# A change to a kernel

A Trainium2 kernel in raw Bass. Each change is traced through the code before it is run; then its result is given, and at the end why.

## The inputs

From the reference program:

~~~python
kernel_name = 'mk_decoder_preln_d4_seqx_r8_fec6e7'
~~~

The reference program's inputs, by name, type and shape:

~~~text
x: float32 [8, 256, 128]
ctx_1024: float32 [8, 512, 128]
mask_SxS2_bf1: bool [256, 512]
mask_BxS2_ik0: int32 [8, 512]
L0_attn_w_qkv: float32 [128, 3072]
L0_attn_w_out: float32 [1024, 128]
L0_attn_b_out: float32 [128]
L0_xattn_Wq: float32 [128, 128]
L0_xattn_bq: float32 [128]
L0_xattn_Wk: float32 [128, 128]
L0_xattn_bk: float32 [128]
L0_xattn_Wv: float32 [128, 128]
L0_xattn_bv: float32 [128]
L0_xattn_Wo: float32 [128, 128]
L0_xattn_bo: float32 [128]
L0_ffn_gate_w: float32 [8, 128]
L0_ffn_w13_weight: float32 [8, 512, 128]
L0_ffn_w2_weight: float32 [8, 128, 256]
L1_attn_Wq: float32 [128, 128]
L1_attn_bq: float32 [128]
L1_attn_Wk: float32 [128, 128]
L1_attn_bk: float32 [128]
L1_attn_Wv: float32 [128, 128]
L1_attn_bv: float32 [128]
L1_xattn_Wq: float32 [128, 128]
L1_xattn_bq: float32 [128]
L1_xattn_Wk: float32 [128, 128]
L1_xattn_bk: float32 [128]
L1_xattn_Wv: float32 [128, 128]
L1_xattn_bv: float32 [128]
L1_ffn_W_r: float32 [128, 128]
L1_ffn_W_k: float32 [128, 128]
L1_ffn_W_v: float32 [128, 128]
L1_ffn_mu_r: float32 [128]
L1_ffn_mu_k: float32 [128]
L2_attn_W_qkv: float32 [128, 384]
L2_attn_b_qkv: float32 [384]
L2_attn_W_proj: float32 [128, 128]
L2_attn_b_proj: float32 [128]
L2_xattn_Wq: float32 [128, 128]
L2_xattn_bq: float32 [128]
L2_xattn_Wk: float32 [128, 128]
L2_xattn_bk: float32 [128]
L2_xattn_Wv: float32 [128, 128]
L2_xattn_bv: float32 [128]
L2_xattn_Wo: float32 [128, 128]
L2_xattn_bo: float32 [128]
L2_ffn_clip_x: float32 [1]
L2_ffn_clip_down: float32 [1]
L2_ffn_w_gate: float32 [352, 128]
L2_ffn_w_up: float32 [352, 128]
L2_ffn_w_down: float32 [128, 352]
L3_attn_W_q: float32 [128, 128]
L3_attn_b_q: float32 [128]
L3_attn_W_k: float32 [128, 128]
L3_attn_b_k: float32 [128]
L3_attn_W_v: float32 [128, 128]
L3_attn_b_v: float32 [128]
L3_attn_W_o: float32 [128, 128]
L3_attn_b_o: float32 [128]
L3_xattn_Wq: float32 [128, 128]
L3_xattn_Wk: float32 [128, 128]
L3_xattn_Wv: float32 [128, 128]
L3_xattn_Wo: float32 [128, 128]
L3_xattn_Wg: float32 [128, 128]
L3_xattn_bg: float32 [128]
L3_ffn_qweights: int32 [6, 128, 128]
L3_ffn_scales: float32 [6, 128, 8]
L3_ffn_biases: float32 [6, 128]
L3_ffn_lora_a: float32 [6, 32, 128]
L3_ffn_lora_b: float32 [6, 128, 32]
L3_ffn_ln_gamma: float32 [3, 128]
L3_ffn_ln_beta: float32 [3, 128]
~~~

## The kernel

This version passes the check below. Parts that the changes do not touch are left out, as marked.

~~~python
from contextlib import ExitStack
import numpy as np
import concourse.bass as bass
from concourse import mybir
F32 = mybir.dt.float32
BF16 = mybir.dt.bfloat16
U8 = mybir.dt.uint8
I32 = mybir.dt.int32
ALU = mybir.AluOpType
ACT = mybir.ActivationFunctionType
X = mybir.AxisListType.X
ENG = mybir.EngineType
P = 128
B, S, SC, D = 8, 256, 512, 128
# ... lines 15 to 17 left out
H, DH = 16, 8
PAIRS = H // 2
# ... lines 20 to 31 left out
HALF = PAIRS // 2
VW = 32
XH, XDH = 16, 64
XI = XH * XDH
NE, NI = 8, 256
# ... lines 37 to 42 left out
        self.sem = ctx.enter_context(nc.semaphore(name))
        self.base = 0
    def at(self, n):
        return n + self.base
    def advance(self, n):
        self.base += n
# ... lines 49 to 54 left out
    def advance(self, **counts):
        for name, n in counts.items():
            self[name].advance(n)
# ... lines 58 to 65 left out
    c.xn = sb("xn", [P, T], F32)
# ... lines 67 to 80 left out
    c.ps = ctx.enter_context(nc.psum_tensor("ps", [P, 8, NT], F32))
    c.sig = Signals(ctx, nc)
# ... lines 83 to 101 left out
        self.c, self.at = c, start
# ... lines 103 to 130 left out
        mm = c_matmul(pe, out[:, j:j + 1], square[:, j * P:(j + 1) * P], c.mean_w[:, 0:1])
# ... lines 132 to 134 left out
        mm = c_matmul(pe, out[:, j * P:(j + 1) * P], rstd[:, j:j + 1].to_broadcast([P, P]), c.ident[:, :])
# ... lines 136 to 194 left out
    def advance(self):
        self.c.sig.advance(ln_mean=4, ln_centred=4, ln_square=4, ln_var=4, ln_std=4, ln_rstd=4, ln_spread=4, ln_scaled=4)
# ... lines 197 to 259 left out
    first = FirstLoads(c)
# ... lines 261 to 272 left out
            sp.wait_ge(g["made"].sem, g["made"].at(4))
# ... lines 274 to 300 left out
                pool.memset(c.q_stack[i][:, :, :], 1.0).then_inc(g["made"].sem, 1)
                pool.memset(c.k_stack[i][:, :, :], 1.0).then_inc(g["made"].sem, 1)
            pool.wait_ge(g["cleared"].sem, g["cleared"].at(2))
            for i in range(2):
                pool.memset(c.v_pad[i][:, :, :, DH:DH + 1], 1.0).then_inc(g["made"].sem, 1)
    norm.advance()
    g.advance(x_in0=16, x_in1=16, x_in2=16, x_in3=16, consts_in=16, mean_made=1, cleared=2, made=6)
def make_masks(c, pool):
    g, first = c.sig, FirstLoads(c)
    pool.wait_ge(g["loaded"].sem, g["loaded"].at(96))
    pool.tensor_scalar(c.mask_b[:, :], first.masks, -1.0, -NEG, ALU.add, ALU.mult).then_inc(g["made"].sem, 1)
    pool.tensor_scalar(c.kmask_b[:, :], first.kmask, 0.0, NEG, ALU.is_equal, ALU.mult).then_inc(g["made"].sem, 1)
def linear_attention(c):
    nc, g, ps = c.nc, c.sig, c.ps
# ... lines 315 to 322 left out
    qtok = [cv.f32(2, XI) for _ in range(2)]
    qtmp = [cv.f32(XI) for _ in range(2)]
    ktok = cv.f32(2, XI)
    cbd = cv.f32(NB, P)
    through = cv.f32(NB, P)
    folded = cv.f32(P)
# ... lines 329 to 347 left out
    with nc.Block() as block:
        @block.gpsimd
        def _(pool):
            pool.memset(cbd[:, :, :], 0.0).then_inc(g["cleared"].sem, 1)
            make_masks(c, pool)
            def step(it, par, front, back):
                s = it * 2 + par
                for t in range(2 if front else 0):
                    pool.wait_ge(g["q_recip"].sem, g["q_recip"].at(s * 2 + t + 1))
                    pool.tensor_tensor(heads(qtok[par][:, t, :]), heads(qtok[par][:, t, :]),
                                       qrec[t].unsqueeze(2).to_broadcast([P, XH, XDH]), ALU.mult).then_inc(g["q_soft"].sem, 1)
            steps(ENG.Pool, step)
        @block.tensor
        def _(pe):
            pe.wait_ge(g["weights_in"].sem, g["weights_in"].at(16))
            def step(it, par, front, back):
# ... lines 364 to 366 left out
                prv = 1 - par
# ... lines 368 to 381 left out
                def turn(u):
# ... lines 383 to 390 left out
                    for j in range(4):
                        mm = pe.transpose(ps[:, 4 + u % 2, j * P:(j + 1) * P],
                                          kexp[prv][:, 4 * q4 + j, t * P:(t + 1) * P], c.ident[:, :])
# ... lines 394 to 401 left out
                    turn(2)
                    turn(3)
                if front:
                    k_proj(1)
                if back:
                    pe.wait_ge(g["q_soft"].sem, g["q_soft"].at(s * 2))
                    pe.wait_ge(g["k_kept"].sem, g["k_kept"].at(b * 4 + 4))
                    for u in range(2):
                        for j in range(4):
                            blk = slice((4 * u + j) * P, (4 * u + j + 1) * P)
                            for t in range(2):
                                mm = pe.matmul(ps[:, 4 + u, j * P:(j + 1) * P], ktok[:, t, blk], qtok[prv][:, t, blk],
                                               start=(t == 0), stop=(t == 1))
                        mm.then_inc(g["context"].sem, 1)
                if front:
                    q_proj(0)
                    k_proj(2)
                    k_proj(3)
                if back:
                    pe.wait_ge(g["context_kept"].sem, g["context_kept"].at(s * 2))
                    if not (first and par == 1):
                        pe.wait_ge(g["folded"].sem, g["folded"].at(b))
# ... lines 424 to 431 left out
                if back:
# ... lines 433 to 436 left out
                    pe.wait_ge(g["folded"].sem, g["folded"].at(s))
                    pe.matmul(ps[:, 7, 0:S], folded, xst[prv], start=True, stop=True).then_inc(g["out_proj"].sem, 1)
            steps(ENG.PE, step)
        @block.scalar
        def _(act):
            def step(it, par, front, back):
# ... lines 443 to 445 left out
                if front:
                    if not first:
                        act.wait_ge(g["out_proj"].sem, g["out_proj"].at(s - 1))
                    act.activation(xst[par], c.xn[:, bass.ds(s * S, S)], ACT.Identity).then_inc(g["staged"].sem, 1)
                if back:
                    for u in range(4):
# ... lines 452 to 455 left out
                        act.activation(ktok[:, t, q4 * NT:(q4 + 1) * NT], ps[:, 4 + u % 2, :], ACT.Identity).then_inc(g["k_kept"].sem, 1)
# ... lines 457 to 469 left out
                for t in range(2):
                    if front:
                        act.wait_ge(g["q_less_max"].sem, g["q_less_max"].at(s * 2 + t + 1))
                        act.activation(qtok[par][:, t, :], qtmp[t], ACT.Exp, scale=SCALE).then_inc(g["q_exp"].sem, 1)
                    if back and t == 0:
                        act.wait_ge(g["fold"].sem, g["fold"].at(s))
                        act.activation(folded, ps[:, 6, 0:P], ACT.Identity).then_inc(g["folded"].sem, 1)
            steps(ENG.Activation, step)
        @block.vector
        def _(dve):
            def step(it, par, front, back):
# ... lines 481 to 483 left out
                prv = 1 - par
# ... lines 485 to 488 left out
                def q_max(t):
                    q = heads(ps[:, 2:4, :].rearrange("p a n -> p (a n)"))
                    dve.wait_ge(g["q_proj"].sem, g["q_proj"].at(s * 2 + t + 1))
                    dve.tensor_reduce(qmax[t], q, X, ALU.max).then_inc(g["q_max"].sem, 1)
# ... lines 493 to 497 left out
                def q_sum(t):
                    dve.wait_ge(g["q_exp"].sem, g["q_exp"].at(s * 2 + t + 1))
                    dve.tensor_reduce(qsum[t], heads(qtok[par][:, t, :]), X, ALU.add).then_inc(g["q_sum"].sem, 1)
# ... lines 501 to 504 left out
                if back:
# ... lines 506 to 508 left out
                    dve.reciprocal(krec, ksum[prv]).then_inc(g["k_recip"].sem, 1)
# ... lines 510 to 534 left out
    g.advance(weights_in=16, cleared=1, loaded=96, made=2)
# ... lines 536 to 568 left out
    at = slice(t0 * step, t1 * step)
# ... lines 570 to 576 left out
    def __init__(self, sync, tensor, scalar, vector, gpsimd, advance, parts=0, values=0, norm=None):
        self.sync, self.tensor, self.scalar, self.vector, self.gpsimd = sync, tensor, scalar, vector, gpsimd
        self.advance, self.parts, self.values, self.norm = advance, parts, values, norm
def gate_tiles(c):
    return Carver(c, A_GATE).f32(T // NT, NT)
def project(c, slot, name, nk, from_ctx, key_mask, begun=False, gated=False):
    nc, g, ps = c.nc, c.sig, c.ps
# ... lines 584 to 607 left out
    first = 1 + max(units.index(x) for x in [("q", 0)] + [("k", u) for u in range(NKU)])
# ... lines 609 to 624 left out
        for hf in range(2):
# ... lines 626 to 685 left out
    def scalar(act):
        def second(n):
# ... lines 688 to 690 left out
            act.activation(part[:, 1, u * NT:(u + 1) * NT], rest[:, n % 4, :], ACT.Identity).then_inc(g["part1"].sem, 1)
# ... lines 692 to 778 left out
    def advance():
        norm.advance()
        n = len(units)
        g.advance(qk_proj=n, v_proj=nv, part0=n, rest=n, part1=n, parts=n, v_kept=nv, stored_first=2 * STORES)
        g[f"loaded{slot}"].advance(16)
        if from_ctx:
            g.advance(**{f"ctx_in{t}": 16 for t in TS})
        if gated:
            g.advance(gate_in=4, gate_out=4)
    return Program(sync, tensor, scalar, vector, gpsimd, advance, len(units), nv, norm)
def load_stacks(c, sp, par, hf, q_at, k_at, nk, key_mask_at=None):
    sem = c.sig[f"stacked{par}{hf}"].sem
    prs = slice(HALF * hf, HALF * hf + HALF)
    for e in range(2):
        for stack, scratch, at, m in ((c.q_stack, c.q_scratch, q_at, S), (c.k_stack, c.k_scratch, k_at, nk)):
# ... lines 794 to 807 left out
        self.mx = [fold(sm[:, 32 * i:32 * i + 32], (2, 2, 2, HALF)) for i in range(2)]
# ... lines 809 to 812 left out
def attend_steps(nc, engine, body, unrolled=False):
# ... lines 814 to 824 left out
def attend_transfers(c, buf, sp, nk, key_mask, made):
    g = c.sig
    def load(b, hf):
        if b > 1:
            sp.wait_ge(g["logits"].sem, g["logits"].at((b - 2) * H + H // 2 * (hf + 1)))
# ... lines 830 to 837 left out
    for hf in range(2):
# ... lines 839 to 863 left out
    for hf in range(2):
        sp.wait_ge(g[f"max_placed{hf}"].sem, g[f"max_placed{hf}"].at(32 * B))
def attend_split(c, buf, pool, s, hf, par):
    g = c.sig
    n = buf.nm[par][:, hf, :, :, :].rearrange("p e t r -> p t e r")
    part = buf.parts[par][:, hf, :, :, :, :]
    ones = buf.ones.unsqueeze(1).unsqueeze(1).to_broadcast([P, 2, 2, HALF])
    pool.wait_ge(g["row_max"].sem, g["row_max"].at(s * 2 + hf + 1))
    pool.tensor_tensor(part[:, :, :, 0, :], n, ones, ALU.mult).then_inc(g["max_rounded"].sem, 1)
    pool.wait_ge(g["max_rounded"].sem, g["max_rounded"].at(s * 2 + hf + 1))
    pool.tensor_tensor(part[:, :, :, 1, :], n, part[:, :, :, 0, :], ALU.subtract).then_inc(g["negmax"].sem, 1)
def attend_pool(c, buf, pool, nch, made, causal=False):
    g = c.sig
    pool.memset(buf.ones, 1.0).then_inc(g["cleared"].sem, 1)
    pool.wait_ge(g["cleared"].sem, g["cleared"].at(1))
    pool.wait_ge(g["v_kept"].sem, g["v_kept"].at(made.values))
    def step(it, par, front, back, before):
        s = it * 2 + par
        if back:
            attend_split(c, buf, pool, s - 1, 1, 1 - par)
        for i in range(H):
            if front and i == (4 if causal else 0):
                if before:
                    pool.wait_ge(g["summed"].sem, g["summed"].at((s - 1) * GROUPS))
                pool.tensor_copy(c.v_pad[par][:, 0:nch, :, 0:DH],
                                 buf.vt[:, bass.ds(s * (SC // P), nch), :].rearrange("p c (h d) -> p c h d", h=H))\
                    .then_inc(g["v_padded"].sem, 1)
            if back and causal:
                pool.wait_ge(g["probs"].sem, g["probs"].at((s - 1) * H + i + 1))
                diag = buf.probs[i % 8][:, 0:3 * P].rearrange("p (a n) -> p a n", a=3)[:, 0::2, :]
                pool.affine_select(diag, diag, [[0, 2], [1, P]], ALU.is_ge, 0.0, 0, -1).then_inc(g["masked"].sem, 1)
            if front and i == (9 if causal else 0):
                attend_split(c, buf, pool, s, 0, par)
    attend_steps(c.nc, ENG.Pool, step, causal)
def turned_max(c, hf):
    col = (3 - hf) * P
    return c.ps[0:16, 6, col:col + P].bitcast(BF16)
def turn_max(c, buf, pe, hf, s, par, first, kept):
    g = c.sig
    if kept is not None:
        pe.wait_ge(g["summed_out0"].sem, g["summed_out0"].at(kept))
    pe.wait_ge(g["negmax"].sem, g["negmax"].at(s * 2 + hf + 1))
    if not first:
        pe.wait_ge(g["turned_out"].sem, g["turned_out"].at((s - 1) * 2 + hf + 1))
    for t in range(2):
        mm = pe.transpose(turned_max(c, hf)[:, t * P:(t + 1) * P],
                          buf.parts[par][:, hf, t, :, :, :].rearrange("p e a r -> p (e a r)"), c.ident_b[:, :])
    mm.then_inc(g["turned"].sem, 1)
def keep_max(c, buf, act, s, hf, first):
# ... lines 913 to 917 left out
    act.activation(buf.maxrow[hf][0:16, :], turned_max(c, hf), ACT.Identity).then_inc(g["turned_out"].sem, 1)
def attend_halves(c, pe, i, it, s, par, front, back, loads):
    g = c.sig
    hf = i // (H // 2)
# ... lines 922 to 927 left out
def sum_waits(c, pe, grp, b, first, front, ready="probs"):
    g = c.sig
    pe.wait_ge(g[ready].sem, g[ready].at(b * H + 4 * grp + 4))
# ... lines 931 to 935 left out
    if grp == 0 or grp == 2 and front:
        pe.wait_ge(g["turned_out"].sem, g["turned_out"].at(b * 2 + 2 + grp // 2))
def attend_wide(c, masked, made):
    nc, g, ps = c.nc, c.sig, c.ps
    buf = AttendBuffers(c, True)
    nch = SC // P
    LOADS = 4
    NSCORE = 2 * H
    LATE = 5
    scale = DH ** -0.5
    def sync(sp):
        attend_transfers(c, buf, sp, SC, False, made)
    def gpsimd(pool):
        attend_pool(c, buf, pool, nch, made)
    def tensor(pe):
        def score_unit(i, t, s, par, first):
            n = 2 * i + t
            if not (first and par == 0 and n < 2):
                pe.wait_ge(g["maxed"].sem, g["maxed"].at(s * NSCORE + n - 1))
            e, pr = i % 2, i // 2
            pe.matmul(ps[:, t, :], c.q_stack[par][64 * e:64 * e + ROW_MAX, pr, t * P:(t + 1) * P],
                      c.k_stack[par][64 * e:64 * e + ROW_MAX, pr, :], start=True, stop=True, skip_group_check=True)\
              .then_inc(g["scores"].sem, 1)
        def logit_mask(i, half, rows, first):
            r, m = slice(64 * rows, 64 * rows + 64), M_XT + 2 * S * half
            return pe.matmul(ps[:, 2 + 2 * (i % 2) + half, :], c.ident_b[r, :], c.mask_b[r, m:m + 2 * S],
                             start=first, stop=False, skip_group_check=True)
        def logit_half(i, half, prv):
            e, pr = 1 - i % 2, i // 2
            bank = 2 + 2 * (i % 2) + half
            for ch in (2 * half, 2 * half + 1):
                mm = pe.matmul(ps[:, bank, (ch % 2) * S:(ch % 2 + 1) * S],
                               c.k_stack[prv][64 * e:64 * e + ROWS, pr, ch * P:(ch + 1) * P],
                               c.q_stack[prv][64 * e:64 * e + ROWS, pr, :], start=not masked, stop=True, skip_group_check=True)
            return mm
        def sum_piece(grp, piece, b, par, first, front=True):
            if piece == 0:
                sum_waits(c, pe, grp, b, first, front)
            for j in range(4):
                i = 4 * grp + j
                mm = pe.matmul(ps[32 * j:32 * j + 32, 6 + grp % 2, 0:S], c.v_pad[par][:, piece, head_of(i), :],
                               buf.probs[i % 8][:, piece * S:(piece + 1) * S], start=(piece == 0),
                               stop=(piece == nch - 1), skip_group_check=True)
            if piece == nch - 1:
                mm.then_inc(g["summed"].sem, 1)
        def step(it, par, front, back, before):
            first = isinstance(it, int) and it == 0
            s = it * 2 + par
            b, prv = s - 1, 1 - par
            for i in range(H):
                if i % (H // 2) == 0:
# ... lines 987 to 989 left out
                elif first and not masked and i < LATE:
# ... lines 991 to 995 left out
                if back and not (first and i < 2):
                    pe.wait_ge(g["probs"].sem, g["probs"].at(b * H + i - 1))
# ... lines 998 to 1003 left out
                if back:
                    mm = logit_half(i, 1, prv)
                    if masked:
                        mm.then_inc(g["half_masked"].sem, 1)
                n = i - LATE
                if back and n >= 0:
                    sum_piece(n // 4, n % 4, b, prv, first, front)
                if before and n < 0:
                    sum_piece((n + H) // 4, n % 4, s - 2, par, False)
                if back and masked:
                    pe.wait_ge(g["half_masked"].sem, g["half_masked"].at((b * H + i) * 2 + 2))
# ... lines 1015 to 1018 left out
                if back:
                    logit_half(i, 0, prv).then_inc(g["logits"].sem, 1)
            if not front:
                for n in range(H - LATE, H):
                    sum_piece(n // 4, n % 4, b, prv, False)
        pe.wait_ge(g["v_kept"].sem, g["v_kept"].at(made.values))
        attend_steps(nc, ENG.PE, step)
    def scalar(act):
        act.activation(c.small[:, 648:649], c.consts[:, C_EPS:C_EPS + 1], ACT.Exp)
        def keep(grp, b):
            act.wait_ge(g["summed"].sem, g["summed"].at(b * GROUPS + grp + 1))
            act.activation(buf.summed[:, grp, bass.ds(b * S, S)], ps[:, 6 + grp % 2, 0:S], ACT.Identity)\
               .then_inc(g[f"summed_out{grp % 2}"].sem, 1)
        def step(it, par, front, back, before):
            first = isinstance(it, int) and it == 0
            s = it * 2 + par
            b = s - 1
            for i in range(H):
                if back and i == 3:
                    keep_max(c, buf, act, b, 1, first)
                if front and i == 11:
                    keep_max(c, buf, act, s, 0, first and par == 0)
                if back:
                    if first and i == LATE:
                        act.wait_ge(g["stored_q"].sem, g["stored_q"].at(STORES))
                    act.wait_ge(g["logits"].sem, g["logits"].at(b * H + i + 1))
                    if not (first and i < 8):
                        act.wait_ge(g["summed"].sem, g["summed"].at(b * GROUPS + (i - 8) // 4 + 1))
                    bank = 2 + 2 * (i % 2)
                    act.activation(buf.probs[i % 8], ps[:, bank:bank + 2, :].rearrange("p a n -> p (a n)"), ACT.Exp,
                                   scale=scale).then_inc(g["probs"].sem, 1)
# ... lines 1050 to 1053 left out
            if not front:
                keep(GROUPS - 2, b)
                keep(GROUPS - 1, b)
        attend_steps(nc, ENG.Activation, step)
    def vector(dve):
        def step(s):
            par = s % 2
            for n in range(NSCORE):
                i, t = n // 2, n % 2
                hf, e, pr = i // 8, i % 2, i // 2 % HALF
                out = buf.mx[par][:, hf, e, t, pr:pr + 1]
                dve.wait_ge(g["scores"].sem, g["scores"].at(s * NSCORE + n + 1))
                if masked:
                    dve.tensor_tensor_reduce(buf.junk[t], ps[:, t, :], c.mask_b[:, M_X + t * SC:M_X + (t + 1) * SC], 1.0, FLOOR,
                                             op0=ALU.add, op1=ALU.max, accum_out=out).then_inc(g["maxed"].sem, 1)
                else:
                    dve.tensor_reduce(out, ps[:, t, :], X, ALU.max).then_inc(g["maxed"].sem, 1)
                if n % H == H - 1:
                    dve.wait_ge(g["maxed"].sem, g["maxed"].at(s * NSCORE + n + 1))
                    dve.tensor_scalar(buf.nm[par][:, hf, :, :, :], buf.mx[par][:, hf, :, :, :], FLOOR, -1.0, ALU.max, ALU.mult)\
                       .then_inc(g["row_max"].sem, 1)
        for s in range(B):
            step(s)
    def advance():
        if masked:
            g["half_masked"].advance(2 * H * B)
        attend_advance(c, NSCORE, LOADS)
    return Program(sync, tensor, scalar, vector, gpsimd, advance)
def attend_advance(c, nscore, loads):
    c.sig.advance(row_max=2 * B, cleared=1, scores=nscore * B, stored_q=STORES, stored_k1=STORES, stored_k2=STORES, stored_k3=STORES, maxed=nscore * B, negmax=2 * B, turned=2 * B, turned_out=2 * B,
                  logits=H * B, probs=H * B, summed=GROUPS * B, summed_out0=2 * B, summed_out1=2 * B, v_padded=B, max_rounded=2 * B,
                  max_placed0=32 * B, max_placed1=32 * B,
                  **{f"stacked{i}{j}": 16 * loads * B // 2 for i in range(2) for j in range(2)})
def attend_short(c, key_mask, made, gated=False):
    nc, g, ps = c.nc, c.sig, c.ps
    buf = AttendBuffers(c, False)
    nch = S // P
    LOADS = 6 if key_mask else 4
    NSCORE = H // 2
# ... lines 1093 to 1096 left out
    def gpsimd(pool):
        attend_pool(c, buf, pool, nch, made, True)
    def tensor(pe):
        def mask_bank(bank, m):
            out, rhs = ps[:, bank, 0:3 * P], c.mask_b[:, m:m + 3 * P]
            out, rhs = (v.rearrange("p (a n) -> p a n", a=3)[:, 0::2, :] for v in (out, rhs))
            pe.matmul(out, c.ident_b[:, :], rhs, start=True, stop=False, skip_group_check=True)
        def score_mask(pr, s, par, first):
            if not (first and par == 0 and pr < 2):
                pe.wait_ge(g["maxed"].sem, g["maxed"].at(s * NSCORE + pr - 1))
            for e in range(2):
                mask_bank(2 * (pr % 2) + e, M)
        def scores(i, part, par):
# ... lines 1110 to 1113 left out
            if part == 0:
                pe.matmul(ps[:, bank, 0:P], q[:, 0:P], k[:, 0:P], start=False, stop=True, skip_group_check=True)
            else:
                mm = pe.matmul(ps[:, bank, P:3 * P], q[:, P:S], k[:, 0:S], start=False, stop=True, skip_group_check=True)
                if e:
                    mm.then_inc(g["scores"].sem, 1)
        def logit_bank(i, b, first):
            if not (first and i < 2):
                pe.wait_ge(g["probs"].sem, g["probs"].at(b * H + i - 1))
# ... lines 1123 to 1134 left out
        def sum_piece(grp, piece, b, par, first, front=True):
            if piece == 0:
                sum_waits(c, pe, grp, b, first, front, "masked")
# ... lines 1138 to 1147 left out
        def step(it, par, front, back, before):
            first = isinstance(it, int) and it == 0
            s = it * 2 + par
            b, prv = s - 1, 1 - par
# ... lines 1152 to 1179 left out
    def scalar(act):
# ... lines 1181 to 1185 left out
        def step(it, par, front, back, before):
# ... lines 1187 to 1189 left out
            for i in range(H):
# ... lines 1191 to 1194 left out
                if back:
                    act.wait_ge(g["logits"].sem, g["logits"].at(b * H + i + 1))
# ... lines 1197 to 1207 left out
    def vector(dve):
# ... lines 1209 to 1211 left out
        def step(it, par, front, back, before):
            s = it * 2 + par
            b = s - 1
            for pr in range(H // 2):
                hf = pr // HALF
                if front:
                    dve.wait_ge(g["scores"].sem, g["scores"].at(s * NSCORE + pr + 1))
                    bank = 2 * (pr % 2)
                    dve.tensor_reduce(buf.m3[par][:, hf, :, pr % HALF, :],
                                      ps[:, bank:bank + 2, 0:3 * P].rearrange("p e (a n) -> p e a n", a=3), X, ALU.max)\
                       .then_inc(g["maxed"].sem, 1)
                if front and pr % HALF == HALF - 1:
                    m, m3 = buf.mx[par][:, hf, :, :, :], buf.m3[par][:, hf, :, :, :]
                    dve.wait_ge(g["maxed"].sem, g["maxed"].at(s * NSCORE + pr + 1))
# ... lines 1226 to 1228 left out
                    dve.tensor_scalar(buf.nm[par][:, hf, :, :, :], m, FLOOR, -1.0, ALU.max, ALU.mult).then_inc(g["row_max"].sem, 1)
# ... lines 1230 to 1236 left out
    def advance():
        g["over_blocks"].advance(4 * B)
        g["masked"].advance(H * B)
        attend_advance(c, NSCORE, LOADS)
# ... lines 1241 to 1243 left out
def shift_attention(c, slot, name):
    nc, g, ps = c.nc, c.sig, c.ps
# ... lines 1246 to 1275 left out
        at = PAD + SU * u - 2 * o
# ... lines 1277 to 1283 left out
    with nc.Block() as block:
# ... lines 1285 to 1288 left out
        def _(pool):
# ... lines 1290 to 1299 left out
            def multiply(u):
                if u:
                    pool.wait_ge(g["scores"].sem, g["scores"].at(u))
# ... lines 1303 to 1314 left out
        def _(pe):
# ... lines 1316 to 1327 left out
            def score(u):
# ... lines 1329 to 1334 left out
                masked = u < 2
                if masked:
                    for hh in range(2):
                        at = M_SHIFT + (2 * u + hh) * NS * SU // 2
                        pe.matmul(ps[:, SB + hh, 0:cols], c.ident_b[:, :], c.mask_b[:, at:at + cols], start=True, stop=False,
                                  skip_group_check=True)
# ... lines 1341 to 1346 left out
                mm.then_inc(g["scores"].sem, 1)
            def spread_own(u):
                if u:
                    pe.wait_ge(g["own_weighted"].sem, g["own_weighted"].at(u))
                for b in range(B):
                    mm = pe.matmul(ps[:, ZB, SU * b:SU * (b + 1)], pick[:, b, :], soft[u % 2][:, 0, :], start=True, stop=True,
                                   skip_group_check=True)
                mm.then_inc(g["own_spread"].sem, 1)
            def spread(u, h):
# ... lines 1356 to 1360 left out
                for j in range(4):
                    r = slice(32 * j, 32 * j + 32)
                    mm = pe.matmul(ps[:, j, 0:(n - 1) * SU], c.consts[r, C_HEAD + P * h:C_HEAD + P * h + P],
                                   soft[u % 2][r, 1:n, :].rearrange("p o n -> p (o n)"), start=True, stop=True,
                                   skip_group_check=True)
# ... lines 1366 to 1419 left out
        def _(dve):
            norm_dve(norm, dve)
            def multiply_own(u):
                if u:
                    dve.wait_ge(g["scores"].sem, g["scores"].at(u))
# ... lines 1425 to 1429 left out
            def less_max(u):
                n = 1 + 2 * npairs(u)
                sc = ps[:, SB:SB + 2, 0:n * SU // 2].rearrange("p h (o n) -> p h o n", o=n)
                dve.wait_ge(g["scores"].sem, g["scores"].at(u + 1))
                dve.tensor_reduce(top, sc.rearrange("p h o n -> p h n o"), X, ALU.max).then_inc(g["max_raw"].sem, 1)
# ... lines 1435 to 1440 left out
            def divide(u):
# ... lines 1442 to 1445 left out
                dve.tensor_reduce(tot, e.rearrange("p o m -> p m o"), X, ALU.add).then_inc(g["summed"].sem, 1)
# ... lines 1447 to 1497 left out
    g.advance(cleared=3, picks=4, qkv_kept=12, qkv_proj=12, scores=NU, pool_products=pool_products[-1],
              dve_products=dve_products[-1], weighted=weighted[NU], added=added[NU], less_max=NU, normed=NU, own_weighted=NU,
              own_spread=NU, spread=2 * NU, residual=NU, out_proj=NU, probs=NU, max_raw=NU, summed=NU, recip=NU)
    g[f"loaded{slot}"].advance(16)
def combine(c, slot, norm, guard=False, gated=False):
    nc, g, ps = c.nc, c.sig, c.ps
# ... lines 1504 to 1515 left out
    def tensor(pe):
        for h in range(2):
            for k in range(GROUPS):
                for t in TS:
                    at = 28 - H * h - 4 * k
                    b = 2 * t + h
                    mm = pe.matmul(ps[32 * t:32 * t + 32, 0, 0:S], c.consts[:, C_DEN + at:C_DEN + at + 32],
                                   summed[:, k, b * S:(b + 1) * S], start=(h + k == 0), stop=(h == 1 and k == GROUPS - 1),
                                   skip_group_check=True)
# ... lines 1525 to 1547 left out
    def scalar(act):
        for t in TS:
            act.wait_ge(g["num"].sem, g["num"].at(t + 1))
            act.activation(num[:, t, :], ps[:, 1 + t % 2, :], ACT.Identity).then_inc(g["num_kept"].sem, 1)
# ... lines 1552 to 1581 left out
    def advance():
        g.advance(den=1, den_recip=1, num=NTI, num_kept=NTI, den_spread=NTI, quotient=NTI, out_proj=NTI, added=NTI)
        if gated:
            g.advance(num_gated=NTI)
        if guard:
            g.advance(den_fixed=1)
# ... lines 1588 to 1621 left out
def batch_attention(c):
    nc, g, ps = c.nc, c.sig, c.ps
# ... lines 1624 to 1641 left out
        at = slice(SU * u, SU * (u + 1))
# ... lines 1643 to 1645 left out
    with nc.Block() as block:
        @block.gpsimd
        def _(pool):
# ... lines 1649 to 1652 left out
            def multiply(u):
                if u:
                    pool.wait_ge(g["scores"].sem, g["scores"].at(u))
# ... lines 1656 to 1667 left out
        def _(pe):
# ... lines 1669 to 1685 left out
            def score(u):
# ... lines 1687 to 1691 left out
                pe.matmul(ps[:, bank, :], c.ident_b[:, :], c.mask_b[:, M_EARLIER:M_EARLIER + B * SU], start=True, stop=False,
                          skip_group_check=True)
                for h in range(2):
                    for j in range(4):
                        n = 2 * j + 2
                        mm = pe.matmul(ps[32 * j:32 * j + 32, bank, 0:n * SU], c.consts[:, C_HSUM + 32 * h:C_HSUM + 32 * h + 32],
                                       prod[:, 2 * j + h, 0:n, :].rearrange("p o n -> p (o n)"), start=False, stop=(h == 1),
                                       skip_group_check=True)
                mm.then_inc(g["scores"].sem, 1)
            def spread(u, h):
# ... lines 1702 to 1705 left out
                for j in range(4):
                    r, n = slice(32 * j, 32 * j + 32), (2 * j + 2) * SU
                    mm = pe.matmul(ps[:, j, 0:n], c.consts[r, C_HEAD + P * h:C_HEAD + P * h + P],
                                   soft[u % 2][r, :, :].rearrange("p o n -> p (o n)")[:, 0:n], start=True, stop=True,
                                   skip_group_check=True)
                mm.then_inc(g["spread"].sem, 1)
            def gather(u, p, o, start, stop):
                return pe.matmul(ps[:, OB + u % 2, 2 * p * SU:], c.ident[:, :],
                                 pairs_out[u % 2][p][:, o, :, :].rearrange("p b n -> p (b n)"), start=start, stop=stop,
                                 skip_group_check=True)
# ... lines 1716 to 1746 left out
        def _(act):
            def keep(t):
                if t == 0:
                    act.wait_ge(g["turn_made"].sem, g["turn_made"].at(12))
                for n in range(3):
# ... lines 1752 to 1759 left out
                    else:
                        act.activation(vp[:, 1 + 2 * t:3 + 2 * t, :], ps[:, 4 + m % 2, :].rearrange("p (b s) -> p b s", b=2),
                                       ACT.Identity, bias=tw.cols[:, 4:5]).then_inc(g["qkv_kept"].sem, 1)
# ... lines 1763 to 1768 left out
        def _(dve):
            norm_dve(norm, dve)
            def multiply(u):
                if u:
                    dve.wait_ge(g["scores"].sem, g["scores"].at(u))
                products(dve, u, 0).then_inc(g["dve_products"].sem, 1)
            def less_max(u):
                sc = ps[:, SB + u % 2, :].rearrange("p (o n) -> p o n", o=B)
                dve.wait_ge(g["scores"].sem, g["scores"].at(u + 1))
                dve.tensor_reduce(top, sc.rearrange("p o n -> p n o"), X, ALU.max).then_inc(g["max_raw"].sem, 1)
# ... lines 1779 to 1783 left out
            def divide(u):
                e = soft[u % 2]
                dve.wait_ge(g["probs"].sem, g["probs"].at(u + 1))
                dve.tensor_reduce(total, e.rearrange("p o m -> p m o"), X, ALU.add).then_inc(g["summed"].sem, 1)
# ... lines 1788 to 1829 left out
    g.advance(turn_in=48, turn_made=12, cleared=2, qkv_kept=20, qkv_proj=12, scores=NU,
              pool_products=NU * (NP - 1), dve_products=NU, weighted=2 * NU * NP, added=ADDED * NU, less_max=NU, normed=NU,
              spread=2 * NU, residual=NU, out_proj=NU, probs=NU, max_raw=NU, summed=2 * NU, recip=NU)
def wide_head_attention(c, slot):
    nc, g, ps = c.nc, c.sig, c.ps
    w = c.att_w[slot]
    cv = Carver(c)
    nch = SC // P
# ... lines 1838 to 1845 left out
    mx, nb, sums, rec = (fold(sm[:, 4 * i:4 * i + 4], (2, 2)) for i in range(4))
# ... lines 1847 to 1854 left out
    with nc.Block() as block:
        @block.sync
        def _(sp):
            def body(it):
                for par in range(2):
# ... lines 1860 to 1863 left out
                    sp.dma_start(csrc[par][:, :], c.io["ctxT"][:, bass.ds(at, SC)]).then_inc(g[f"src_in{par}"].sem, 16)
            pairs(nc, ENG.SP, body)
        @block.gpsimd
        def _(pool):
            def body(it):
                for par in range(2):
# ... lines 1870 to 1872 left out
                    pool.tensor_copy(qsrc[par][:, :], c.xn[:, bass.ds(b * S, S)]).then_inc(g["staged"].sem, 1)
            pairs(nc, ENG.Pool, body)
        @block.tensor
        def _(pe):
            pe.wait_ge(g[f"loaded{slot}"].sem, g[f"loaded{slot}"].at(16))
            def step(it, par, front, back):
                first = isinstance(it, int) and it == 0 and par == 0
                second = isinstance(it, int) and it == 0 and par == 1
                s, prv = it * 2 + par, 1 - par
# ... lines 1882 to 1908 left out
                if front:
                    for t in range(2):
# ... lines 1911 to 1915 left out
                        pe.matmul(ps[:, 3 + t, :], q[par][:, t * P:(t + 1) * P], k[par][:, :], start=True, stop=True)\
                          .then_inc(g["scores"].sem, 1)
# ... lines 1918 to 1926 left out
        def _(act):
            def step(it, par, front, back):
                second = isinstance(it, int) and it == 0 and par == 1
                s, prv = it * 2 + par, 1 - par
# ... lines 1931 to 1938 left out
                if back:
                    for t in range(2):
# ... lines 1941 to 1943 left out
                        act.activation(pT[:, :, t * P:(t + 1) * P], ps[:, 5 + t, :].rearrange("p (a n) -> p a n", a=nch),
                                       ACT.Identity).then_inc(g["turned_out"].sem, 1)
                if front:
                    for t in range(2):
                        act.wait_ge(g["maxed"].sem, g["maxed"].at(s * 2 + t + 1))
# ... lines 1949 to 1952 left out
        def _(dve):
            def step(it, par, front, back):
                s = it * 2 + par
                b = s - 1
                if front:
# ... lines 1958 to 1961 left out
                    for t in range(2):
                        dve.wait_ge(g["scores"].sem, g["scores"].at(s * 2 + t + 1))
                        dve.tensor_reduce(mx[:, par, t:t + 1], ps[:, 3 + t, :], X, ALU.max).then_inc(g["max_raw"].sem, 1)
                        dve.wait_ge(g["max_raw"].sem, g["max_raw"].at(s * 2 + t + 1))
                        dve.tensor_scalar(nb[:, par, t:t + 1], mx[:, par, t:t + 1], -SCALE, None, ALU.mult)\
                           .then_inc(g["maxed"].sem, 1)
# ... lines 1968 to 1979 left out
    g.advance(staged=B, q_proj=B, k_proj=B, v_proj=B, q_kept=B, k_kept=B, v_kept=B, normed=2 * B, turned=2 * B,
              turned_out=2 * B, probs=2 * B, scores=2 * B, residual=B, summed=B, max_raw=2 * B, maxed=2 * B, recip=2 * B,
              src_in0=16 * B // 2, src_in1=16 * B // 2)
# ... lines 1983 to 2002 left out
def experts(c):
    nc, g, ps = c.nc, c.sig, c.ps
    TT = T // P
# ... lines 2006 to 2014 left out
    lg, e, sc, masked, rank = (cv.f32(TT, NE) for _ in range(5))
    assert cv.at <= A_REST + S
    cv.at = A_REST + S
# ... lines 2018 to 2036 left out
    def tensor(pe):
        def logits(t):
# ... lines 2039 to 2043 left out
            if t == NTI - 1:
                mm.then_inc(g["scores"].sem, 1)
# ... lines 2046 to 2073 left out
        def down(u):
# ... lines 2075 to 2078 left out
            pe.matmul(ps[:, 6 + t % 2, :], w2[:, n * P:(n + 1) * P], slot(u), start=(n == 0), stop=(n == U - 1),
                      skip_group_check=True).then_inc(g["down"].sem, 1)
# ... lines 2081 to 2091 left out
    def scalar(act):
# ... lines 2093 to 2097 left out
        def keep_share(p):
# ... lines 2099 to 2101 left out
            act.activation(share_e[p % 2], ps[:, p % 2, :], ACT.Identity).then_inc(g["share_out"].sem, 1)
        norm_act(norm, act)
        act.activation(c.small[:, NT:NT + 1], c.consts[:, C_EPS:C_EPS + 1], ACT.Exp)
        act.wait_ge(g["maxed"].sem, g["maxed"].at(1))
# ... lines 2106 to 2113 left out
        made, done = [0], [0]
# ... lines 2115 to 2132 left out
        dve.memset(more, 0.0).then_inc(g["made"].sem, 1)
        dve.memset(more4, 0.0).then_inc(g["made"].sem, 1)
        dve.wait_ge(g["made"].sem, g["made"].at(3))
        dve.wait_ge(g["scores"].sem, g["scores"].at(1))
        lp = ps[:, 0, 0:TT * NE].rearrange("p (t e) -> p t e", t=TT)
        link(dve.tensor_reduce(red, lp, X, ALU.max))
        dve.tensor_tensor(lg, lp, wide(red), ALU.subtract).then_inc(g["maxed"].sem, 1)
# ... lines 2140 to 2188 left out
        pool.memset(shareT, 0.0).then_inc(g["made"].sem, 1)
# ... lines 2190 to 2200 left out
    def advance():
        norm.advance()
        g.advance(weights_in=16, experts_in=16, late_in=32, scores=1, shares=1, shares_kept=2, turned=1, maxed=1, probs=1, made=3, compared=2 * 3 + 2 * (NE - 1),
                  route_chain=links[0], share_in=N // 2, share_out=N // 2, gate=N, up=N, silu=N, gated=N, act_made=N, down=N, residual=NTI)
    return Program(sync, tensor, scalar, vector, gpsimd, advance, norm=norm)
def token_shift_ffn(c):
    nc, g, ps = c.nc, c.sig, c.ps
# ... lines 2208 to 2306 left out
    g.advance(weights_in=16, cleared=1, shift_step=NTI, k_relu=NTI, k_square=NTI, mixed=2 * NTI, down=NTI, r_out=NTI,
              gated=NTI, k_proj=NTI, q_proj=NTI)
# ... lines 2309 to 2366 left out
    def advance(self):
        self.c.sig.advance(late_in=32, lora_in=48, dequant=2, centring=1, lora_centred=1, lora_kept=2, lora_turned=3)
def quantised_ffn(c):
    nc, g, ps = c.nc, c.sig, c.ps
# ... lines 2371 to 2375 left out
    cv.at = A_REST + S
# ... lines 2377 to 2384 left out
    sig, amax = sm[:, 64:66], sm[:, 68:71]
# ... lines 2386 to 2390 left out
    made = [0]
# ... lines 2392 to 2595 left out
            pool.tensor_scalar(part(wr, i), part(wr, i), MAGIC - 128.0, MAGIC + 127.0, ALU.max, ALU.min).then_inc(g["made"].sem, 1)
# ... lines 2597 to 2602 left out
    def advance():
        norm.advance()
        lora.advance()
        g.advance(quant_chain=made[0], weights_in=32, w_scaled=1, w_rounded=3, made=3, w_quant=3, turned=3, weights_kept=2, w_down_kept=1,
                  clip_sig=1, x_max=3, max_turned=2, scaled=2, rounded=NTI + N, lifted=NTI + N, quantised=NTI + (U - 1) * NTI,
                  gate=N, up=N, silu=N, gated=N, h_max=NTI + 1, h_topped=NTI, down=NTI, residual=NTI)
# ... lines 2609 to 2710 left out
    def advance():
        norm.advance()
# ... lines 2713 to 2736 left out
    def advance():
        made.advance()
        attend.advance()
# ... lines 2740 to 2772 left out
    def advance():
        end.advance()
        follow.advance()
# ... lines 2776 to 2916 left out
~~~

## The check

Each version is built for the chip and then run in the instruction-level simulator with its race detector on. The run must end, and the outputs must be finite and agree with the reference within bounds. A version can fail by a data race, a semaphore race, a deadlock, NaN or inf, wrong values, a read of memory that it has not written, or a refusal by the build. The simulator fills memory that was never written with NaN and refuses most reads of bytes that still belong to an earlier tile. The race detector takes semaphore waits and drains, with what follows from them, as order. Queue order serves between TensorE's matmuls and transposes, except in the row-tile case below; on another engine it does not order a compute instruction's write after an earlier compute instruction's read, whatever the distance. It also counts as data races, when nothing orders them, two engines on one PSUM bank and 32-partition quadrant, reads included; two matmuls from different row tiles of one tiling mode into one bank and quadrant; and two Pool instructions in which different Q7 cores both read or both write the same 16 partitions, the cores being counted from each operand's start partition. A wait on an engine's compute instruction covers its earlier compute instructions. Most reads of SBUF or PSUM bytes last written under another tensor's name are refused, padding included.

## Change 1, to the kernel above

~~~diff
--- before.py
+++ after.py
@@ -872,7 +872,7 @@
     pool.tensor_tensor(part[:, :, :, 0, :], n, ones, ALU.mult).then_inc(g["max_rounded"].sem, 1)
     pool.wait_ge(g["max_rounded"].sem, g["max_rounded"].at(s * 2 + hf + 1))
     pool.tensor_tensor(part[:, :, :, 1, :], n, part[:, :, :, 0, :], ALU.subtract).then_inc(g["negmax"].sem, 1)
-def attend_pool(c, buf, pool, nch, made, causal=False):
+def attend_pool(c, buf, pool, nch, made, causal=False, reduce=()):
     g = c.sig
     pool.memset(buf.ones, 1.0).then_inc(g["cleared"].sem, 1)
     pool.wait_ge(g["cleared"].sem, g["cleared"].at(1))
@@ -893,8 +893,26 @@
                 diag = buf.probs[i % 8][:, 0:3 * P].rearrange("p (a n) -> p a n", a=3)[:, 0::2, :]
                 pool.affine_select(diag, diag, [[0, 2], [1, P]], ALU.is_ge, 0.0, 0, -1).then_inc(g["masked"].sem, 1)
             if front and i == (9 if causal else 0):
+                for k, j in enumerate(reduce):
+                    if j < H // 2:
+                        fold_copied(c, buf, pool, k, s * len(reduce) + k)
                 attend_split(c, buf, pool, s, 0, par)
+        if front:
+            for k, j in enumerate(reduce):
+                if j >= H // 2:
+                    fold_copied(c, buf, pool, k, s * len(reduce) + k)
     attend_steps(c.nc, ENG.Pool, step, causal)
+FOLDS = (256, 128, 64, 32)
+def fold_copied(c, buf, pool, k, n):
+    g = c.sig
+    pool.wait_ge(g["score_copied"].sem, g["score_copied"].at(n + 1))
+    row = copied_score(c, k)
+    for f, m in enumerate(FOLDS):
+        if f:
+            pool.wait_ge(g["folded"].sem, g["folded"].at(n * len(FOLDS) + f))
+        pool.tensor_tensor(row[:, 0:m], row[:, 0:m], row[:, m:2 * m], ALU.max).then_inc(g["folded"].sem, 1)
+def copied_score(c, k):
+    return c.xn[:, k * SC:(k + 1) * SC]
 def turned_max(c, hf):
     col = (3 - hf) * P
     return c.ps[0:16, 6, col:col + P].bitcast(BF16)
@@ -942,16 +960,25 @@
     LOADS = 4
     NSCORE = 2 * H
     LATE = 5
+    COPIED = () if masked else (2, 10)
+    NCOPY = len(COPIED)
     scale = DH ** -0.5
+    def maxed_through(n):
+        return n + 1 - sum(2 * i <= n < H * (i // 8 + 1) for i in COPIED)
+    def maxed_before(n):
+        return maxed_through(n - 2) if n > 1 else n - 1 - (NCOPY > 0)
     def sync(sp):
         attend_transfers(c, buf, sp, SC, False, made)
     def gpsimd(pool):
-        attend_pool(c, buf, pool, nch, made)
+        attend_pool(c, buf, pool, nch, made, reduce=COPIED)
     def tensor(pe):
         def score_unit(i, t, s, par, first):
             n = 2 * i + t
             if not (first and par == 0 and n < 2):
-                pe.wait_ge(g["maxed"].sem, g["maxed"].at(s * NSCORE + n - 1))
+                if t == 0 and i - 1 in COPIED:
+                    pe.wait_ge(g["score_copied"].sem, g["score_copied"].at(s * NCOPY + COPIED.index(i - 1) + 1))
+                else:
+                    pe.wait_ge(g["maxed"].sem, g["maxed"].at(s * NSCORE + maxed_before(n)))
             e, pr = i % 2, i // 2
             pe.matmul(ps[:, t, :], c.q_stack[par][64 * e:64 * e + ROW_MAX, pr, t * P:(t + 1) * P],
                       c.k_stack[par][64 * e:64 * e + ROW_MAX, pr, :], start=True, stop=True, skip_group_check=True)\
@@ -1038,6 +1065,12 @@
                     keep_max(c, buf, act, b, 1, first)
                 if front and i == 11:
                     keep_max(c, buf, act, s, 0, first and par == 0)
+                if front and i in COPIED:
+                    k = COPIED.index(i)
+                    act.wait_ge(g["scores"].sem, g["scores"].at(s * NSCORE + 2 * i + 1))
+                    if not (first and par == 0):
+                        act.wait_ge(g["row_max"].sem, g["row_max"].at((s - 1) * 2 + i // 8 + 1))
+                    act.activation(copied_score(c, k), ps[:, 0, :], ACT.Identity).then_inc(g["score_copied"].sem, 1)
                 if back:
                     if first and i == LATE:
                         act.wait_ge(g["stored_q"].sem, g["stored_q"].at(STORES))
@@ -1060,6 +1093,8 @@
             par = s % 2
             for n in range(NSCORE):
                 i, t = n // 2, n % 2
+                if t == 0 and i in COPIED:
+                    continue
                 hf, e, pr = i // 8, i % 2, i // 2 % HALF
                 out = buf.mx[par][:, hf, e, t, pr:pr + 1]
                 dve.wait_ge(g["scores"].sem, g["scores"].at(s * NSCORE + n + 1))
@@ -1068,6 +1103,12 @@
                                              op0=ALU.add, op1=ALU.max, accum_out=out).then_inc(g["maxed"].sem, 1)
                 else:
                     dve.tensor_reduce(out, ps[:, t, :], X, ALU.max).then_inc(g["maxed"].sem, 1)
+                if COPIED and n % H == H - 1:
+                    k = hf
+                    j = COPIED[k]
+                    dve.wait_ge(g["folded"].sem, g["folded"].at((s * NCOPY + k + 1) * len(FOLDS)))
+                    dve.tensor_reduce(buf.mx[par][:, hf, j % 2, 0, j // 2 % HALF:j // 2 % HALF + 1], copied_score(c, k)[:, 0:FOLDS[-1]],
+                                      X, ALU.max).then_inc(g["maxed"].sem, 1)
                 if n % H == H - 1:
                     dve.wait_ge(g["maxed"].sem, g["maxed"].at(s * NSCORE + n + 1))
                     dve.tensor_scalar(buf.nm[par][:, hf, :, :, :], buf.mx[par][:, hf, :, :, :], FLOOR, -1.0, ALU.max, ALU.mult)\
@@ -1077,6 +1118,8 @@
     def advance():
         if masked:
             g["half_masked"].advance(2 * H * B)
+        if COPIED:
+            g.advance(score_copied=NCOPY * B, folded=len(FOLDS) * NCOPY * B)
         attend_advance(c, NSCORE, LOADS)
     return Program(sync, tensor, scalar, vector, gpsimd, advance)
 def attend_advance(c, nscore, loads):
~~~

### Trace

1. Hunks in order.
   - `attend_pool` gains `reduce=()`.
   - Inside its step, `fold_copied` runs for j < 8 before `attend_split(s, 0)`, and for j >= 8 at the end of a front step.
   - New `FOLDS`, `fold_copied` (Pool, SBUF, waits `score_copied`, increments `folded`) and `copied_score` (`c.xn[:, k*512:(k+1)*512]`).
   - `attend_wide`: `COPIED = (2, 10)` when not masked, plus `maxed_through` and `maxed_before`; the PE wait of `score_unit` is altered.
   - ACT copies bank 0 into `c.xn` at i = 2 and 10. DVE skips n = 4 and 20, and reduces 32 columns at n = 15 and 31.
   - `advance` adds `score_copied=16` and `folded=64`.

2. Number of `maxed` increments. H = 16 and NSCORE = 32. In a step, n = 0..15 without 4 gives 15, and the added reduce gives 16. n = 16..31 without 20 gives 15, and the added reduce makes 32. The DVE wait `maxed ... at(s * NSCORE + n + 1)` asks for 16 at n = 15 and 32 at n = 31. Both are exact, and `attend_advance` still adds 32 per step.

3. `maxed_through(n)`. n = 3 gives 4. n = 5 gives 6-1 = 5 (0,1,2,3,5). n = 15 gives 15, its own reduce, which precedes the added one. n = 16 gives 17 (16 from the first half, then itself). n = 22 gives 23-1 = 22. n = 30 gives 30. All match the DVE order.

4. `maxed_before` on PE. n = 0 gives s*32-2, which is n = 30 of the previous step (count 30 of 32). n = 1 gives s*32-1, count 31, which is n = 31's own reduce. n = 16 waits 14, n = 17 waits 15, n = 18 waits 17. Could n = 6 overwrite bank 0 under the ACT copy? It takes the other branch, `score_copied ... at(s*2 + 0 + 1)`, and n = 22 takes s*2+2. ACT increments once per copy in the order k = 0, 1, so those values mean exactly the right copies.

5. PSUM bank 0 conflicts, which the Trainium skill's PSUM page counts even between two readers. DVE reads n = 2 from bank 0; PE n = 4 waits for that reduce; ACT waits `scores` at s*32+5, which is n = 4; PE n = 6 waits for ACT; DVE n = 6 waits for PE. DVE on bank 1 at n = 3 or 5 touches another bank. ACT and DVE never meet in bank 0.

6. Folding arithmetic. The row has 512 fp32 columns. The folds take max of [0:256] with [256:512], then 128, 64 and 32. The remaining 32 columns are `[:, 0:FOLDS[-1]]`. Each fold's output equals in0 exactly and is disjoint from in1. Fold f waits `folded` at n*4+f, with n = s*2+k: at s = 0, k = 1 that is 5, 6, 7 after four earlier increments. Fold 0 of k = 1 touches another row, and its data come from ACT. DVE waits (s*2+k+1)*4: 4, 8, ..., 64. The last value equals the advance, 4*2*8. Pool operands are all SBUF, fp32, partition 0 onwards, so each core stays on its own partitions.

7. Does the next copy overwrite a row still in use? ACT at step s waits `row_max` at (s-1)*2 + i//8 + 1. That increment comes from the `tensor_scalar` issued after DVE waited for `maxed`, hence after the row read, and DVE had waited for Pool's folds. For s = 0 there is no prior use as a score row.

8. Destination column. The original is `[:, hf, e, t, pr]`. For j = 2: hf 0, e 0, t 0, pr 1. For j = 10: hf 1, e 0, pr 5 % 4 = 1. The new slice gives the same indices. The added reduce is followed by a `maxed` wait before `mx` is read, so no element is stale.

9. Is `c.xn` free? It is allocated `[P, T]` with 2048 columns, and 1024 are used. The projection with its norm may sit in the same set of programs. ACT's first write waits for a PE score, and PE's projection matmuls precede it in its queue; a wait on an engine's compute instruction covers its earlier compute instructions. PE's reads had themselves to follow the norm's writers. Whether anything later reads the old `xn` as data lies in left-out lines. `combine` takes a `norm`, and the pre-norm naming fits a recomputed `xn`, but the printed lines do not settle it. They show no such reader.

10. The end of the stage: the last DVE reads feed `row_max`, `negmax`, `turned` and `turned_out`, on which PE's final sums depend. A later norm that depends on the output projection therefore follows them.

11. Deadlock, ACT at i = 2. ACT waits for score n = 4 before exp head 2. Of ACT's work, PE in loop 2 waits only for `probs` b*16+1, head 0. The PE sum piece in loop 1 concerns s-2, whose probabilities are done. At i = 10, PE waits for head 8 and the group 1 sum needs heads 0..7; ACT has finished head 9. Neither PE wait needs the exp that follows the copy.

12. Deadlock, Pool. At step s Pool does `attend_split(s-1, 1)`, waits `summed` (s-1)*4, pads V, then folds k = 0. That sum ends in PE loop 4 (n = -1). The first PE wait needing fold 0 is n = 18, loop 9, with count 17. It comes later on PE, so no cycle forms. Fold k = 1 ends step s and needs only ACT i = 10. PE's n = 2 of step s+1 waits count 1 there, which needs the added reduce and fold k = 1, both free of step s+1. With `front` false, Pool and ACT run neither fold nor copy; DVE runs s = 0..7 only.

13. ACT `keep_max(s, 0)` at i = 11 needs `negmax`, hence fold 0 from i = 2, already passed. `keep_max(b, 1)` at i = 3 needs fold 1 of the earlier step, also passed. At s = 0 the copies run in the order 2, 10, then 11.

14. Semaphore names. `folded` is already used by `linear_attention`. Its closing advance is partly left out, so its base cannot be checked. `score_copied` is new; how `Signals` creates names is left out too. Each has a single incrementing engine here, so no wait can be met by different increments. A masked call has `COPIED = ()`: `maxed_before` becomes n-1 for every n, as before.

15. Operand rules. ACT reads 512 fp32 of one PSUM bank into SBUF, and Identity is already used there. The DVE reduce reads SBUF fp32 and writes `[P, 1]`. Max is exact, so the values should equal the former ones.

16. Weighing: counts, order and progress close in the printed lines. The riskiest access is the ACT write into `c.xn`, closed by the `scores` wait at first use and by the `row_max` wait later. What remains is a hidden reader of `xn` or a missing base for `folded`. The forecast is a pass.

Verdict before the run: it passes the check (chance of passing: 83 in 100).

### Result

The version was refused by the build.

~~~text
AssertionError: tensor_tensor on nc.gpsimd: max with in0 dt.float32, in1 dt.float32 and out dt.float32 has no Pool-engine datapath: with a floating-point out the Pool engine runs only pow, or add, subtract and mult on floating-point inputs (neuron-cc: NCC_IBIR766 "the Pool engine only supports pow/add/subtract/mult for float TensorTensor", or NCC_IXCG966 / NCC_IXCG083 when in0 is a 32- or 64-bit integer); use nc.vector.tensor_tensor
  line 904, in attend_pool: attend_steps(c.nc, ENG.Pool, step, causal)
  line 814, in attend_steps: body(0, 0, True, False, False)
  line 898, in step: fold_copied(c, buf, pool, k, s * len(reduce) + k)
  line 913, in fold_copied: pool.tensor_tensor(row[:, 0:m], row[:, 0:m], row[:, m:2 * m], ALU.max).then_inc(g["folded"].sem, 1)
~~~

## Trying a fix

The build stops at the first fold, called from `step` at s = 0. `fold_copied` issues `pool.tensor_tensor(..., ALU.max)` on fp32 slices of `c.xn`. The message says that with a floating-point out the Pool engine runs only pow, add, subtract and mult. The line added by the change set this off, and all four folds of both rows use it. A repair has to supply the larger of two columns through operations that Pool has: subtract low from high, clamp the difference at 0.0 with `tensor_scalar`, and add it to low. The kernel already issues a Pool `tensor_scalar` with `ALU.max`. Moving the folds to `nc.vector`, as the message suggests, would give up the Pool share that the change introduces. Three increments per fold also require the `folded` waits and the advance to be rescaled.

~~~diff
--- before.py
+++ after.py
@@ -904,4 +904,5 @@
     attend_steps(c.nc, ENG.Pool, step, causal)
 FOLDS = (256, 128, 64, 32)
+FOLD_OPS = 3 * len(FOLDS)
 def fold_copied(c, buf, pool, k, n):
     g = c.sig
@@ -909,7 +910,12 @@
     row = copied_score(c, k)
     for f, m in enumerate(FOLDS):
+        low, high = row[:, 0:m], row[:, m:2 * m]
         if f:
-            pool.wait_ge(g["folded"].sem, g["folded"].at(n * len(FOLDS) + f))
-        pool.tensor_tensor(row[:, 0:m], row[:, 0:m], row[:, m:2 * m], ALU.max).then_inc(g["folded"].sem, 1)
+            pool.wait_ge(g["folded"].sem, g["folded"].at(n * FOLD_OPS + 3 * f))
+        pool.tensor_tensor(high, high, low, ALU.subtract).then_inc(g["folded"].sem, 1)
+        pool.wait_ge(g["folded"].sem, g["folded"].at(n * FOLD_OPS + 3 * f + 1))
+        pool.tensor_scalar(high, high, 0.0, None, ALU.max).then_inc(g["folded"].sem, 1)
+        pool.wait_ge(g["folded"].sem, g["folded"].at(n * FOLD_OPS + 3 * f + 2))
+        pool.tensor_tensor(low, low, high, ALU.add).then_inc(g["folded"].sem, 1)
 def copied_score(c, k):
     return c.xn[:, k * SC:(k + 1) * SC]
@@ -1107,5 +1113,5 @@
                     k = hf
                     j = COPIED[k]
-                    dve.wait_ge(g["folded"].sem, g["folded"].at((s * NCOPY + k + 1) * len(FOLDS)))
+                    dve.wait_ge(g["folded"].sem, g["folded"].at((s * NCOPY + k + 1) * FOLD_OPS))
                     dve.tensor_reduce(buf.mx[par][:, hf, j % 2, 0, j // 2 % HALF:j // 2 % HALF + 1], copied_score(c, k)[:, 0:FOLDS[-1]],
                                       X, ALU.max).then_inc(g["maxed"].sem, 1)
@@ -1120,5 +1126,5 @@
             g["half_masked"].advance(2 * H * B)
         if COPIED:
-            g.advance(score_copied=NCOPY * B, folded=len(FOLDS) * NCOPY * B)
+            g.advance(score_copied=NCOPY * B, folded=FOLD_OPS * NCOPY * B)
         attend_advance(c, NSCORE, LOADS)
     return Program(sync, tensor, scalar, vector, gpsimd, advance)
~~~

Every Pool `tensor_tensor` in the folds is now a subtract or an add, and each dependent operation waits for the one before it. A row gives 12 increments, so DVE waits for 12 to 192 and the advance is 192. The folded maximum may differ by a few fp32 roundings, which the softmax normalisation should cancel. What remains is the one-operation Pool `tensor_scalar` form, a hidden reader of `c.xn`, or a base of `folded` that the printed lines do not show. A pass is likelier than not. Chance of passing: 77 in 100.

The patched version passed the check.

The run confirms that the build accepts the subtract, one-operation `tensor_scalar` and add on Pool, and that the check passes with the new counts; the patched version was not run on a chip. The patch cures the fault and keeps the folds on Pool. It gives up the single operation per fold, three taking its place, and the exact maximum. No other printed place needs mending.

## Why change 1 failed

The deciding rule comes from the builder: an engine's instruction has a limited set of ALU operations, and for a Pool `tensor_tensor` the set depends on the dtypes of its output and inputs. The Trainium skill's GPSIMD page lists elementwise max beside add and mul in its engine selection table and steers all three to VectorE; the builder refuses this max outright. Before the change the unmasked maxima came from `dve.tensor_reduce`, and the printed Pool `tensor_tensor` lines used only `ALU.mult` and `ALU.subtract`.

On a chip. The build refuses this version, so no program exists and nothing reaches a chip.

The trace in hindsight. Step 6 went wrong. It settled the new Pool instruction with "Pool operands are all SBUF, fp32, partition 0 onwards, so each core stays on its own partitions". That checks memory, dtype and core split, but never asks whether Pool has this ALU op for a float `tensor_tensor`. Step 15, headed "Operand rules", covers only the ACT copy and the DVE reduce, so the Pool max was passed over twice.

The printed code gave a warning. Every other Pool `tensor_tensor` shown uses `ALU.mult` or `ALU.subtract`. `ALU.max` on Pool appears only in a `tensor_scalar`, a different instruction, and the other printed maxima run on `dve`. This marks the op as new for that engine, though it does not prove a refusal.

Step 16 then named the ACT write into `c.xn` as the riskiest access and left the new Pool instruction out. The recounts in steps 2 to 4 and 6 agree with the printed lines, but they could not bear on a refusal at build. The patched version keeps the copies, the `maxed` counts and the use of `c.xn`, and it passed, so no second fault showed there. The `folded` counts of step 6 were replaced by larger ones, and the exact maximum of step 15 no longer holds in it.

To carry over. When a change puts an elementwise op on Pool, check the combination of instruction, ALU op, and output and input dtypes as well as memory and partitions. By the builder's message, a `tensor_tensor` with float output there takes only pow, or add, subtract and mult on floating-point inputs, and a `tensor_scalar` with max elsewhere is no evidence for it.
